# A change to a kernel

A Trainium2 kernel in Tile for eight cores. Each change is traced through the code before it is run; then its result is given, and at the end why.

## The inputs

From the reference program:

~~~python
kernel_name = 'mk_seq_preln_d1_jaxref_r8_29f8b2'
~~~

The reference program's inputs, by name, type and shape, before any split over the cores:

~~~text
L0_attn_x: bfloat16 [32, 256, 128]
L0_attn_in_proj_w: bfloat16 [512, 128]
L0_attn_conv_w: bfloat16 [256, 256, 4]
L0_attn_conv_b: bfloat16 [256]
L0_attn_dt_w: bfloat16 [256, 256]
L0_attn_dt_b: bfloat16 [256]
L0_attn_A_log: bfloat16 [256, 16]
L0_attn_D: bfloat16 [256]
L0_attn_B_w: bfloat16 [16, 256]
L0_attn_C_w: bfloat16 [16, 256]
L0_attn_out_w: bfloat16 [128, 256]
L0_ffn_sg_w: bfloat16 [256, 128]
L0_ffn_su_w: bfloat16 [256, 128]
L0_ffn_sd_w: bfloat16 [128, 256]
L0_ffn_router_w: bfloat16 [8, 128]
L0_ffn_routing_bias: bfloat16 [8]
L0_ffn_wg: bfloat16 [8, 256, 128]
L0_ffn_wu: bfloat16 [8, 256, 128]
L0_ffn_wd: bfloat16 [8, 128, 256]
~~~

## The kernel

This version passes the check below.

~~~python
import contextlib
import concourse.bass as bass
from concourse import mybir
from concourse.masks import make_identity
F32 = mybir.dt.float32
FR = mybir.dt.float32r
BF = mybir.dt.bfloat16
F16 = mybir.dt.float16
ALU = mybir.AluOpType
ACT = mybir.ActivationFunctionType
ENG = mybir.EngineType
PSUM = bass.MemoryType.PSUM
DRAM = bass.MemoryType.DRAM
GB = (1, 1, 1, 1)
B0 = (0, 1, 2, 3)
NG = len(GB)
S = 256
NS = 16
LOOK = 14
def input_shard_spec():
    return {"L0_attn_x": (("core_a", "core_b", "hbm"), None, None)}
def kernel(tc, ins, outs):
    nc = tc.nc
    out = outs[0]
    g_ = lambda n: ins["L0_attn_" + n]
    f_ = lambda n: ins["L0_ffn_" + n]
    x = g_("x")
    st = contextlib.ExitStack()
    with st:
        cp = st.enter_context(tc.tile_pool(name="const", bufs=1))
        wp = st.enter_context(tc.tile_pool(name="work", bufs=3))
        dp = st.enter_context(tc.tile_pool(name="dram", bufs=1, space=DRAM))
        psy = st.enter_context(tc.tile_pool(name="psy", bufs=1, space=PSUM))
        psb = st.enter_context(tc.tile_pool(name="psb", bufs=3, space=PSUM))
        psa = st.enter_context(tc.tile_pool(name="psa", bufs=1, space=PSUM))
        psm = st.enter_context(tc.tile_pool(name="psm", bufs=3, space=PSUM))
        def ps(name="pm", dt=F32, n=512):
            return psm.tile([128, n], dt, name=name, tag="pm")
        xs = [cp.tile([128, GB[g], 2, 128], BF, name=f"xs{g}") for g in range(NG)]
        def load_x(g):
            nc.sync.dma_start(out=xs[g][:].rearrange("k b p d -> k b (p d)"),
                              in_=x[B0[g]:B0[g] + GB[g]].rearrange("b (k p) d -> k b (p d)", p=2))
        cwb = wp.tile([128, 2, 2, 1024], BF, name="cwb", tag="wb", bufs=1)
        cw = cwb[:, 0]
        win = cp.tile([128, 4, 128], BF, name="win")
        dtw = cp.tile([128, 2, 256], BF, name="dtw")
        bcw = cp.tile([16, 2, 256], BF, name="bcw")
        alog = cp.tile([128, 2, NS], BF, name="alog")
        vec = cp.tile([128, 3, 2], BF, name="vec")
        outw = cp.tile([128, 256], BF, name="outw")
        rwn = cp.tile([8, 128], BF, name="rwn")
        rb = cp.tile([128, 8], BF, name="rb")
        wgT = cp.tile([128, 9, 256], BF, name="wgT")
        wuT = cp.tile([128, 9, 256], BF, name="wuT")
        wdT = cp.tile([128, 2, 9 * 128], BF, name="wdT")
        cwsrc = g_("conv_w")[:, :, :].rearrange("(o p) i k -> p o (i k)", p=128)
        nc.scalar.dma_start(out=cwb[:, 0, 0], in_=cwsrc[:, 0])
        nc.sync.dma_start(out=cwb[:, 0, 1], in_=cwsrc[:, 1])
        nc.scalar.dma_start(out=win[:], in_=g_("in_proj_w")[:, :].rearrange("(o p) d -> p o d", p=128))
        load_x(0)
        nc.scalar.dma_start(out=dtw[:], in_=g_("dt_w")[:, :].rearrange("(o p) i -> p o i", p=128))
        nc.sync.dma_start(out=bcw[:, 0], in_=g_("B_w")[:, :])
        nc.sync.dma_start(out=bcw[:, 1], in_=g_("C_w")[:, :])
        with nc.allow_non_contiguous_dma(reason="small"):
            for i, n in enumerate(("conv_b", "dt_b", "D")):
                nc.gpsimd.dma_start(out=vec[:, i, :], in_=g_(n)[:].rearrange("(o p) -> p o", p=128))
        nc.sync.dma_start(out=alog[:], in_=g_("A_log")[:, :].rearrange("(o p) n -> p o n", p=128))
        def ffn_loads():
            for g in range(1, NG):
                load_x(g)
            nc.sync.dma_start(out=outw[:], in_=g_("out_w")[:, :])
            nc.sync.dma_start(out=rwn[:], in_=f_("router_w")[:, :])
            nc.sync.dma_start(out=rb[:], in_=f_("routing_bias")[:].unsqueeze(0).to_broadcast([128, 8]))
            nc.sync.dma_start_transpose(out=wgT[:, 8], in_=f_("sg_w")[:, :])
            nc.sync.dma_start_transpose(out=wuT[:, 8], in_=f_("su_w")[:, :])
            nc.sync.dma_start_transpose(out=wdT[:, :, 1024:1152], in_=f_("sd_w")[:, :])
            for w_, dst in (("wg", wgT), ("wu", wuT)):
                nc.sync.dma_start_transpose(out=dst[:, 0:8].rearrange("p e i -> p (e i)"), in_=f_(w_)[:, :, :].flatten_outer_dims())
            nc.sync.dma_start_transpose(out=wdT[:, :, 0:1024], in_=f_("wd")[:, :, :].flatten_outer_dims())
        def late_loads():
            yield
            yield
            yield from clear_scratch(1)
            yield from clear_scratch(0)
        idf = cp.tile([128, 128], F32, name="idf")
        make_identity(nc, idf[:])
        idb = cp.tile([128, 128], BF, name="idb")
        idh = cp.tile([128, 128], F16, name="idh")
        idr = cp.tile([128, 128], FR, name="idr")
        nc.vector.tensor_copy(idb[:], idf[:])
        nc.vector.tensor_copy(idr[:], idf[:])
        nc.vector.tensor_copy(idh[:], idf[:])
        ones1 = cp.tile([128, 512], BF, name="ones1")
        nc.vector.memset(ones1[:], 1.0)
        eps1 = cp.tile([128, 128], BF, name="eps1")
        nc.vector.memset(eps1[:], 1e-6 / 128)
        nhalf = cp.tile([128, 4], F32, name="nhalf")
        nc.gpsimd.memset(nhalf[:], -0.5)
        xT = [cp.tile([128, GB[g], S + 4], FR, name=f"xT{g}") for g in range(NG)]
        for g in range(NG):
            nc.gpsimd.memset(xT[g][:].bitcast(F32), 0.0)
        vecf = cp.tile([128, 3, 2], F32, name="vecf")
        nc.vector.tensor_copy(vecf[:], vec[:])
        dtb2 = cp.tile([128, 2], F32, name="dtb2")
        nc.vector.tensor_scalar(out=dtb2[:], in0=vecf[:, 1], scalar1=0.5, scalar2=None, op0=ALU.mult)
        A = cp.tile([128, 2, NS], F32, name="A")
        nc.scalar.activation(A[:], alog[:], ACT.Exp)
        nc.vector.tensor_scalar(out=A[:], in0=A[:], scalar1=-0.5, scalar2=None, op0=ALU.mult)
        diagD = cp.tile([128, 2, 128], FR, name="diagD")
        cwT = cwb[:, 1].rearrange("p a (k o) -> p a k o", k=4)
        Wc = cp.tile([128, 4, 256], FR, name="Wc")
        dtwT = cp.tile([128, 2, 256], FR, name="dtwT")
        wzT = cp.tile([128, 256], FR, name="wzT")
        bT = cp.tile([128, 2, 16], FR, name="bT")
        cT = cp.tile([128, 2, 128], FR, name="cT")
        nc.gpsimd.memset(cT[:].bitcast(F32), 0.0)
        def prep_mamba():
            cwv = cw.rearrange("p o (i k) -> p o i k", k=4)
            for it in range(2):
                pt = ps("pt", BF, 1024)
                for o in range(2):
                    for k in range(4):
                        c = (k * 2 + o) * 128
                        nc.tensor.transpose(pt[:, c:c + 128], cwv[:, o, it * 128:(it + 1) * 128, k], idb[:])
                d = cwT[:, it].rearrange("p k o -> p (k o)")
                nc.scalar.copy(out=d[:, 0:512], in_=pt[:, 0:512])
                nc.vector.tensor_copy(d[:, 512:1024], pt[:, 512:1024])
            for kk in range(2):
                pc = ps()
                for k2 in range(2):
                    k = kk * 2 + k2
                    for it in range(2):
                        nc.tensor.matmul(pc[:, k2 * 256:(k2 + 1) * 256], lhsT=win[:, it, :], rhs=cwT[:, it, k, :],
                                         start=(it == 0), stop=(it == 1))
                d = Wc[:, kk * 2:kk * 2 + 2].rearrange("p k o -> p (k o)")
                if kk == 0:
                    nc.scalar.copy(out=d, in_=pc[:])
                else:
                    nc.vector.tensor_copy(d, pc[:])
        def prep_mamba2():
            pt = ps("pt", BF, 1024)
            for it in range(2):
                for o in range(2):
                    c = (it * 2 + o) * 128
                    nc.tensor.transpose(pt[:, c:c + 128], dtw[:, o, it * 128:(it + 1) * 128], idb[:])
            for it in range(2):
                for s in range(2):
                    c = 512 + (it * 2 + s) * 16
                    nc.tensor.transpose(pt[:, c:c + 16], bcw[:, s, it * 128:(it + 1) * 128], idb[0:16, 0:16])
            nc.vector.tensor_copy(dtwT[:].rearrange("p a b -> p (a b)"), pt[:, 0:512])
            bcv = pt[:, 512:576].rearrange("p (a s n) -> p a s n", a=2, s=2)
            nc.scalar.copy(out=bT[:], in_=bcv[:, :, 0, :])
            nc.scalar.copy(out=cT[:, :, 0:16], in_=bcv[:, :, 1, :])
        def prep_z():
            pt = ps("pt", BF, 1024)
            for o in range(2):
                nc.tensor.transpose(pt[:, o * 128:128 + o * 128], win[:, 2 + o, :], idb[:])
            nc.scalar.copy(out=wzT[:], in_=pt[:, 0:256])
            for o in range(2):
                nc.vector.tensor_scalar(out=diagD[:, o, :], in0=idf[:], scalar1=vecf[:, 2, o:o + 1], scalar2=None, op0=ALU.mult)
        outwT = cp.tile([128, 2, 128], FR, name="outwT")
        rwT = cp.tile([128, 8], F32, name="rwT")
        def prep_ffn():
            pt = ps("pt", BF, 1024)
            for it in range(2):
                nc.tensor.transpose(pt[:, it * 128:it * 128 + 128], outw[:, it * 128:it * 128 + 128], idb[:])
            nc.tensor.transpose(pt[:, 256:264], rwn[:], idb[0:8, 0:8])
            yield
            nc.scalar.mul(out=outwT[:].rearrange("p a b -> p (a b)"), in_=pt[:, 0:256], mul=0.5)
            nc.scalar.copy(out=rwT[:], in_=pt[:, 256:264])
            yield
        TT = [GB[g] * S for g in range(NG)]
        u = [cp.tile([128, 2, TT[g]], FR, name=f"u{g}") for g in range(NG)]
        dt = [cp.tile([128, 2, TT[g]], F32, name=f"dt{g}") for g in range(NG)]
        sz = [cp.tile([128, 2, TT[g]], F32, name=f"sz{g}") for g in range(NG)]
        dtuT = [cp.tile([128, 2 * GB[g], 256], FR, name=f"dtuT{g}") for g in range(NG)]
        BT = [cp.tile([128, 8, 2, 2], FR, name=f"BT{g}") for g in range(NG)]
        drow = [dp.tile([16, TT[g]], F16, name=f"drow{g}") for g in range(NG)]
        dw = [dp.tile([8, TT[g]], F16, name=f"dw{g}") for g in range(NG)]
        zt = cp.tile([128, 512], F32, name="zt")
        nc.gpsimd.memset(zt[:], 0.0)
        dsc = [dp.tile([128, 32 * 128], F32, name=f"dsc{i}") for i in range(2)]
        def clear_scratch(i):
            for c in range(4):
                nc.sync.dma_start(out=dsc[i][:, 1024 * c:1024 * c + 1024].rearrange("p (c f) -> p c f", c=2),
                                  in_=zt[:].unsqueeze(1).to_broadcast([128, 2, 512]))
                yield
        def scatter_b(g):
            v = dsc[g % 2][:]
            with nc.allow_non_contiguous_dma(reason="diagonal"):
                nc.sync.dma_start(out=bass.AP(v.tensor, v.offset, [[32 * 128 + 1, 128], [128, 32]]),
                                  in_=BT[g][:].rearrange("p q j n -> p (q j n)").bitcast(F32))
        mine = [cp.tile([128, GB[g], 2, 128], BF, name=f"mine{g}") for g in range(NG)]
        Cb = [None] * NG
        ev_all = []
        CQ = 2
        def ln_stats(g, src, name):
            nt = 2 * GB[g]
            stt = wp.tile([128, nt, 6], F32, name=f"st{name}", tag="st")
            mv = wp.tile([128, nt, 2], F32, name=f"mv{name}", tag="mv")
            for i in range(nt):
                nc.vector.bn_stats(out=stt[:, i, :], in_=src(i))
            for i in range(nt):
                nc.vector.bn_aggr(out=mv[:, i, :], in_=stt[:, i, :])
            rs = wp.tile([128, nt], F32, name=f"rs{name}", tag="rs")
            nc.vector.tensor_scalar(out=rs[:], in0=mv[:, :, 1], scalar1=1e-5, scalar2=None, op0=ALU.add)
            nc.gpsimd.tensor_tensor(out=rs[:], in0=rs[:], in1=nhalf[:, 0:nt], op=ALU.pow)
            return mv, rs
        def ln_apply(g, src, dst, st_, eng):
            mv, rs = st_
            for i in range(2 * GB[g]):
                eng.tensor_scalar(out=dst[:, i, :], in0=src(i), scalar1=mv[:, i, 0:1], scalar2=rs[:, i:i + 1],
                                        op0=ALU.subtract, op1=ALU.mult)
        def front_x(g):
            nb, nt = GB[g], 2 * GB[g]
            src = lambda i: xs[g][:, i // 2, i % 2, :]
            st_ = ln_stats(g, src, f"a{g}")
            yield
            xl = wp.tile([128, nt, 128], FR, name=f"xl{g}", tag="xl", bufs=1)
            ln_apply(g, src, xl, st_, nc.gpsimd if g else nc.vector)
            yield
            pt = ps()
            for i in range(nt):
                nc.tensor.matmul(pt[:, i * 128:(i + 1) * 128], lhsT=xl[:, i, :], rhs=idr[:], start=True, stop=True)
            yield
            ptv = pt[:, 0:nt * 128].rearrange("d (b p k) -> d b k p", b=nb, p=2)
            nc.scalar.copy(out=xT[g][:, :, 4:S + 4].rearrange("d b (k p) -> d b k p", p=2), in_=ptv)
        def load_c(g):
            q = len(Cb[g])
            if q < NS // CQ:
                t = wp.tile([128, CQ, TT[g]], F16, name=f"Cb{g}_{q}", tag="Cb", bufs=8)
                nc.sync.dma_start(out=t[:], in_=drow[g][CQ * q:CQ * q + CQ, :].unsqueeze(0).to_broadcast([128, CQ, TT[g]]))
                Cb[g].append(t)
        def front(g):
            nb, nt, T = GB[g], 2 * GB[g], TT[g]
            pus = []
            for o in range(2):
                pu = ps()
                for k in range(4):
                    nc.tensor.matmul(pu[:, 0:T], lhsT=Wc[:, k, o * 128:(o + 1) * 128],
                                     rhs=xT[g][:, :, 1 + k:1 + k + S], start=(k == 0), stop=(k == 3))
                pus.append(pu)
            yield
            for o in range(2):
                nc.scalar.activation(u[g][:, o, :], pus[o][:, 0:T], ACT.Identity, bias=vecf[:, 0, o:o + 1])
            pds = []
            for o in range(2):
                pd = ps()
                for it in range(2):
                    nc.tensor.matmul(pd[:, 0:T], lhsT=dtwT[:, it, o * 128:(o + 1) * 128], rhs=u[g][:, it, :], start=(it == 0), stop=(it == 1))
                pds.append(pd)
            pb = ps()
            for i in range(nt):
                for it in range(2):
                    nc.tensor.matmul(pb[:, i * 16:(i + 1) * 16], lhsT=u[g][:, it, i * 128:(i + 1) * 128], rhs=bT[:, it, :],
                                     start=(it == 0), stop=(it == 1))
            yield
            dth = wp.tile([128, 2, T], F32, name=f"dth{g}", tag="t4", bufs=2)
            for o in range(2):
                nc.scalar.activation(dth[:, o, :], pds[o][:, 0:T], ACT.Tanh, scale=0.5, bias=dtb2[:, o:o + 1])
            nc.scalar.mul(out=BT[g][:].rearrange("p q j n -> p j q n"), in_=pb[:, 0:nt * 16].rearrange("p (j q n) -> p j q n", j=2, n=2), mul=0.5)
            pc = ps()
            for it in range(2):
                nc.tensor.matmul(pc[:, 0:T], lhsT=cT[:, it, :], rhs=u[g][:, it, :], start=(it == 0), stop=(it == 1))
            yield
            nc.vector.tensor_scalar(out=dt[g][:], in0=dth[:], scalar1=1.0, scalar2=2e-4, op0=ALU.add, op1=ALU.max)
            crow = wp.tile([16, T], F16, name=f"crow{g}", tag="th", bufs=3)
            nc.scalar.copy(out=crow[:], in_=pc[0:16, 0:T])
            Cb[g] = []
            if g:
                scatter_b(g)
            else:
                nc.sync.dma_start(out=drow[g][:], in_=crow[:])
                for q in range(8):
                    load_c(g)
            dtu = wp.tile([128, 2, T], FR, name=f"dtu{g}", tag="t4", bufs=2)
            nc.vector.tensor_tensor(out=dtu[:], in0=dt[g][:], in1=u[g][:].bitcast(F32), op=ALU.mult)
            for o in range(2):
                nc.vector.memset(dt[g][:, o].rearrange("p (b t) -> p b t", t=S)[:, :, 0:1], 1e30)
            pts = []
            for h in range(nb):
                pt = ps()
                for i2 in range(2):
                    for o in range(2):
                        c = (i2 * 2 + o) * 128
                        nc.tensor.matmul(pt[:, c:c + 128], lhsT=dtu[:, o, (2 * h + i2) * 128:(2 * h + i2 + 1) * 128], rhs=idr[:],
                                         start=True, stop=True)
                pts.append(pt)
            yield
            for h in range(nb):
                nc.scalar.copy(out=dtuT[g][:, 2 * h:2 * h + 2, :].rearrange("p a d -> p (a d)"), in_=pts[h][:])
            if g:
                nc.sync.dma_start(out=drow[g][:], in_=crow[:])
                yield
        def zpath(g):
            T = TT[g]
            pzs = []
            for o in range(2):
                pz = ps()
                nc.tensor.matmul(pz[:, 0:T], lhsT=wzT[:, o * 128:(o + 1) * 128], rhs=xT[g][:, :, 4:S + 4], start=True, stop=True)
                pzs.append(pz)
            yield
            th = wp.tile([128, 2, T], F32, name="thz", tag="t4", bufs=2)
            for o in range(2):
                nc.scalar.activation(th[:, o], pzs[o][:, 0:T], ACT.Tanh, scale=0.5)
            yield
            for o in range(2):
                nc.vector.scalar_tensor_tensor(out=sz[g][:, o, :], in0=th[:, o], scalar=1.0, in1=pzs[o][:, 0:T], op0=ALU.add, op1=ALU.mult)
            yield
        def units(g):
            return [(g, q, o, b) for q in range(NS // 2) for o in range(2) for b in range(GB[g])]
        allu = [q for g in range(NG) for q in units(g)]
        atile = {}
        def exp_unit(i):
            g, q, o, b = allu[i]
            nb = GB[g]
            if b == 0 and (nb == 2 or o == 0):
                t = wp.tile([128, 2, 2, S], F32, name="a", tag="a", bufs=LOOK // 2 + 1)
                if nb == 2:
                    for j in range(2):
                        nc.scalar.activation(t[:, :, j, :], dt[g][:, o, :].rearrange("p (b t) -> p b t", b=nb), ACT.Exp,
                                             scale=A[:, o, 2 * q + j:2 * q + j + 1])
                    for b2 in range(2):
                        atile[(g, q, o, b2)] = t[:, b2]
                else:
                    for o2 in range(2):
                        for j in range(2):
                            nc.scalar.activation(t[:, o2, j, :], dt[g][:, o2, :], ACT.Exp, scale=A[:, o2, 2 * q + j:2 * q + j + 1])
                        atile[(g, q, o2, 0)] = t[:, o2]
        diag = {}
        Yt = {}
        def diag_unit(g, q):
            t = wp.tile([128, 2, 2, 128], FR, name="diag", tag="diag", bufs=5)
            if g == 0:
                nc.gpsimd.affine_select(out=t[:], in_=BT[g][:, q].bitcast(F32).unsqueeze(3).to_broadcast([128, 2, 2, 128]),
                                        pattern=[[0, 2], [0, 2], [-1, 128]],
                                        compare_op=ALU.is_equal, fill=0.0, base=0, channel_multiplier=1)
            else:
                nc.sync.dma_start(out=t[:].rearrange("p a b t -> p (a b t)").bitcast(F32), in_=dsc[g % 2][:, 512 * q:512 * q + 512])
            diag[(g, q)] = t
        def start_y(g):
            for b in range(GB[g]):
                t = psy.tile([128, 512], F32, name=f"Y{g}_{b}", tag="Y")
                Yt[(g, b)] = t
                for o in range(2):
                    nc.tensor.matmul(t[:, o * S:(o + 1) * S], lhsT=diagD[:, o, :], rhs=u[g][:, o, b * S:(b + 1) * S], start=(o == 0), stop=False,
                                     skip_group_check=True)
        pbt, hct = {}, {}
        DV = lambda i: (i % 3 == 2 if i < 16 else i % 11 == 10) or i >= len(allu) - 2
        def prod_b(i):
            g, q, o, b = allu[i]
            if (g, q) not in diag:
                diag_unit(g, q)
            dg = diag[(g, q)]
            pb = psb.tile([128, 2, 2, 128], F32, name="pb", tag="pb")
            pbt[i] = pb
            nc.tensor.matmul(pb[:], lhsT=eps1[:], rhs=ones1[:], start=True, stop=False, skip_group_check=True)
            for j in range(2):
                nc.tensor.matmul(pb[:, :, j, :], lhsT=dtuT[g][:, 2 * b + j, o * 128:(o + 1) * 128], rhs=dg[:, 2 * b + j, :, :],
                                 start=False, stop=(j == 1), skip_group_check=True)
        def scan_unit(i):
            g, q, o, b = allu[i]
            while len(Cb[g]) < min(NS // CQ, q + 4):
                load_c(g)
            dv = DV(i)
            h = wp.tile([128, 2, S], F16 if dv else F32, name="h", tag="h")
            nc.vector.tensor_tensor_scan(out=h[:].rearrange("p a t -> p (a t)"), data0=atile[(g, q, o, b)].rearrange("p a t -> p (a t)"),
                                         data1=pbt.pop(i)[:].rearrange("p a j t -> p (a j t)"), initial=0.0, op0=ALU.mult, op1=ALU.add)
            hC = wp.tile([128, 2, S], F16 if dv else FR, name="hC", tag="hC", bufs=4)
            eng = nc.vector if dv else nc.gpsimd
            eng.tensor_tensor(out=hC[:], in0=h[:], in1=Cb[g][q][:, :, b * S:(b + 1) * S], op=ALU.mult)
            hct[i] = hC
        def add_y(i):
            g, q, o, b = allu[i]
            hC = hct.pop(i)
            for j in range(2):
                nc.tensor.matmul(Yt[(g, b)][:, o * S:(o + 1) * S], lhsT=idh[:] if DV(i) else idr[:], rhs=hC[:, j, :],
                                 start=False, stop=(q == NS // 2 - 1 and j == 1), skip_group_check=True)
        def top2(g, pp):
            nt = 2 * GB[g]
            nc.vector.tensor_scalar(out=pp[:], in0=pp[:], scalar1=0.5, scalar2=0.5, op0=ALU.mult, op1=ALU.add)
            m8 = wp.tile([128, nt, 8], F32, name=f"m8{g}", tag="m8")
            for i in range(nt):
                nc.vector.max(out=m8[:, i, :], in_=pp[:, i, :])
            ssum = wp.tile([128, nt], F32, name=f"ssum{g}", tag="ssum")
            nc.vector.tensor_tensor(out=ssum[:], in0=m8[:, :, 0], in1=m8[:, :, 1], op=ALU.add)
            nc.vector.memset(m8[:, :, 2:8], -1.0)
            rep = wp.tile([128, nt, 8], F32, name=f"rep{g}", tag="rep")
            for i in range(nt):
                nc.vector.match_replace(out=rep[:, i, :], in_to_replace=m8[:, i, :], in_values=pp[:, i, :], imm_value=0.0)
            rsum = wp.tile([128, nt], F32, name=f"rsum{g}", tag="rsum")
            nc.vector.reciprocal(rsum[:], ssum[:])
            nc.vector.tensor_tensor(out=pp[:], in0=pp[:], in1=rep[:], op=ALU.subtract)
            wv = wp.tile([128, nt, 8], F16, name=f"wv{g}", tag="wv")
            nc.vector.tensor_tensor(out=wv[:], in0=pp[:], in1=rsum[:].unsqueeze(2).to_broadcast([128, nt, 8]), op=ALU.mult)
            return wv
        def finish(g, acc, x1):
            nc.vector.tensor_tensor(out=mine[g][:].rearrange("k b p d -> k (b p) d"), in0=acc[:], in1=x1[:], op=ALU.add)
            nb, tail = GB[g], g == NG - 1
            if not ev_all:
                ev_all.append(cp.tile([128, 8 * 4 * 256], BF, name="every"))
            every = ev_all[0][:, 2048 * B0[g]:2048 * (B0[g] + nb)].rearrange("k (r b f) -> k r b f", r=8, b=nb)
            mv_ = mine[g][:].rearrange("k b p d -> k (b p d)")
            ev = every.rearrange("k r b f -> k r (b f)")
            with tc.collective(replica_groups=[list(range(8))], shared_outs=[ev], sems=1) as cc:
                (recv,) = cc.sems
                inc = cc.remote_dma_broadcast_einops(ev, mv_, remote_sem=recv, repeat="R p f -> S p R f")
                cc.wait_inc(recv, inc, acquire=[ev])
            ov = out[:, :, :].rearrange("(r b) (k p) d -> k r b (p d)", b=4, p=2)
            for b in range(nb):
                if tail:
                    for hf in range(2):
                        (nc.sync if hf else nc.scalar).dma_start(out=ov[:, 4 * hf:4 * hf + 4, B0[g] + b, :], in_=every[:, 4 * hf:4 * hf + 4, b, :])
                else:
                    nc.sync.dma_start(out=ov[:, :, B0[g] + b, :], in_=every[:, :, b, :])
        def post_tail(g):
            T, nt = S, 2
            yz = wp.tile([128, 2, 2, 128], FR, name=f"yz{g}", tag="t4", bufs=2)
            for o in range(2):
                nc.vector.tensor_tensor(out=yz[:, o].rearrange("q p k -> q k p"),
                                        in0=Yt[(g, 0)][:, o * S:(o + 1) * S].rearrange("q (k p) -> q k p", p=2),
                                        in1=sz[g][:, o, :].rearrange("q (k p) -> q k p", p=2), op=ALU.mult)
            px = ps()
            for i in range(nt):
                for o in range(2):
                    nc.tensor.matmul(px[:, i * 128:(i + 1) * 128], lhsT=yz[:, o, i, :], rhs=outwT[:, o, :], start=(o == 0), stop=(o == 1))
            yield
            x1 = wp.tile([128, nt, 128], F32, name=f"x1_{g}", tag="x1", bufs=2)
            nc.vector.tensor_tensor(out=x1[:].rearrange("k i d -> k (i d)"), in0=px[:, 0:nt * 128],
                                    in1=xs[g][:].rearrange("k b p d -> k (b p d)"), op=ALU.add)
            st_ = ln_stats(g, lambda i: x1[:, i, :], f"b{g}")
            yield
            xt = wp.tile([128, nt, 128], F32, name=f"xt{g}", tag="th", bufs=3)
            ln_apply(g, lambda i: x1[:, i, :], xt, st_, nc.vector if g == NG - 1 else nc.gpsimd)
            if g < NG - 1:
                yield
            pt = ps()
            for i in range(nt):
                nc.tensor.transpose(pt[:, i * 128:(i + 1) * 128], xt[:, i, :], idf[:])
            yield
            xtF = wp.tile([128, T], F32, name=f"xtF{g}", tag="th", bufs=3)
            nc.vector.tensor_copy(xtF[:], pt[:, 0:T])
            xtT = wp.tile([128, T], F16, name=f"xtT{g}", tag="xtT", bufs=2)
            nc.scalar.copy(out=xtT[:], in_=pt[:, 0:T])
            pr = ps()
            for i in range(nt):
                nc.tensor.matmul(pr[:, i * 8:(i + 1) * 8], lhsT=xtF[:, i * 128:(i + 1) * 128], rhs=rwT[:], start=True, stop=True)
            lg = wp.tile([128, nt, 8], F32, name=f"lg{g}", tag="lg")
            nc.vector.tensor_tensor(out=lg[:], in0=pr[:, 0:nt * 8].rearrange("p (a b) -> p a b", b=8), in1=rb[:].unsqueeze(1).to_broadcast([128, nt, 8]), op=ALU.add)
            order = [8] + list(range(8))
            sgb = [wp.tile([128, 4, 512], F16, name=f"sgb{c}", tag="a", bufs=LOOK // 2 + 1) for c in range(3)]
            sgt = [sgb[q // 4][:, q % 4] for q in range(9)]
            def gate(q):
                pg = ps()
                for it in range(2):
                    nc.tensor.matmul(pg[:, it * T:(it + 1) * T], lhsT=wgT[:, order[q], it * 128:(it + 1) * 128], rhs=xtT[:], start=True, stop=True)
                nc.scalar.activation(sgt[q], pg[:], ACT.Silu)
            acc = psa.tile([128, nt, 128], F32, name=f"acc{g}", tag="acc")
            hht = {}
            xws = []
            def up(q, rhs, direct):
                pu = psb.tile([128, 512], F32, name="puy", tag="pb")
                for it in range(2):
                    nc.tensor.matmul(pu[:, it * T:(it + 1) * T], lhsT=wuT[:, order[q], it * 128:(it + 1) * 128], rhs=rhs, start=True, stop=True)
                hh = wp.tile([128, 512], F16, name="hh", tag="hh", bufs=3)
                hht[q] = hh
                if direct:
                    nc.vector.tensor_tensor(out=hh[:], in0=sgt[q], in1=pu[:], op=ALU.mult)
                else:
                    us = wp.tile([128, 512], F16, name="us", tag="us")
                    nc.scalar.copy(out=us[:], in_=pu[:])
                    nc.vector.tensor_tensor(out=hh[:], in0=sgt[q], in1=us[:], op=ALU.mult)
            def upx(q):
                up(q, xws[(q - 1) // 2][:, (q - 1) % 2], q % 2 == 1)
            def down(q):
                hh = hht.pop(q)
                for it in range(2):
                    for i in range(nt):
                        nc.tensor.matmul(acc[:, i, :], lhsT=hh[:, it * T + i * 128:it * T + (i + 1) * 128],
                                         rhs=wdT[:, it, order[q] * 128:(order[q] + 1) * 128],
                                         start=(q == 0 and it == 0 and i == 0), stop=(q == 8 and it == 1), skip_group_check=True)
            def scale2(c):
                pw = (psm if c % 2 else psy).tile([128, 2, T], F32, name="pwb", tag="pm" if c % 2 else "Y")
                for j in range(2):
                    for i in range(nt):
                        nc.tensor.matmul(pw[:, j, i * 128:(i + 1) * 128], lhsT=wv[:, i, 2 * c + j:2 * c + j + 1].to_broadcast([128, 128]),
                                         rhs=idh[:], start=True, stop=True)
                xw = wp.tile([128, 2, T], F16, name=f"xw{g}", tag="xwt", bufs=4)
                xb = xtT[:].unsqueeze(1).to_broadcast([128, 2, T])
                if c < 2:
                    nc.vector.tensor_tensor(out=xw[:], in0=xb, in1=pw[:], op=ALU.mult)
                else:
                    pws = wp.tile([128, 2, T], F16, name="pws", tag="us")
                    nc.scalar.copy(out=pws[:], in_=pw[:])
                    nc.vector.tensor_tensor(out=xw[:], in0=xb, in1=pws[:], op=ALU.mult)
                xws.append(xw)
            gate(0)
            gate(1)
            pp = wp.tile([128, nt, 8], F32, name=f"pp{g}", tag="pp")
            nc.scalar.activation(pp[:], lg[:], ACT.Tanh, scale=0.5)
            up(0, xtT[:], True)
            gate(2)
            gate(3)
            wv = top2(g, pp)
            down(0)
            gate(4)
            scale2(0)
            scale2(1)
            gate(5)
            upx(1)
            upx(2)
            gate(6)
            scale2(2)
            upx(3)
            down(1)
            upx(4)
            down(2)
            gate(7)
            scale2(3)
            upx(5)
            down(3)
            gate(8)
            upx(6)
            down(4)
            upx(7)
            down(5)
            upx(8)
            down(6)
            down(7)
            down(8)
            finish(g, acc, x1)
            yield
        def post(g):
            nb, nt, T = GB[g], 2 * GB[g], TT[g]
            tail = g == NG - 1
            yz = wp.tile([128, 2, nb, 2, 128], FR, name=f"yz{g}", tag="t4", bufs=2)
            for b in range(nb):
                for o in range(2):
                    nc.vector.tensor_tensor(out=yz[:, o, b].rearrange("q p k -> q k p"),
                                            in0=Yt[(g, b)][:, o * S:(o + 1) * S].rearrange("q (k p) -> q k p", p=2),
                                            in1=sz[g][:, o, b * S:(b + 1) * S].rearrange("q (k p) -> q k p", p=2), op=ALU.mult)
            px = ps()
            for i in range(nt):
                for o in range(2):
                    nc.tensor.matmul(px[:, i * 128:(i + 1) * 128], lhsT=yz[:, o, i // 2, i % 2, :], rhs=outwT[:, o, :],
                                     start=(o == 0), stop=(o == 1))
            yield
            x1 = wp.tile([128, nt, 128], F32, name=f"x1_{g}", tag="x1", bufs=2)
            nc.vector.tensor_tensor(out=x1[:].rearrange("k i d -> k (i d)"), in0=px[:, 0:nt * 128],
                                    in1=xs[g][:].rearrange("k b p d -> k (b p d)"), op=ALU.add)
            st_ = ln_stats(g, lambda i: x1[:, i, :], f"b{g}")
            yield
            xt = wp.tile([128, nt, 128], F32, name=f"xt{g}", tag="th", bufs=3)
            ln_apply(g, lambda i: x1[:, i, :], xt, st_, nc.vector if g == NG - 1 else nc.gpsimd)
            if g < NG - 1:
                yield
            pt = ps()
            for i in range(nt):
                nc.tensor.transpose(pt[:, i * 128:(i + 1) * 128], xt[:, i, :], idf[:])
            yield
            xtF = wp.tile([128, T], F32, name=f"xtF{g}", tag="th", bufs=3)
            nc.vector.tensor_copy(xtF[:], pt[:, 0:T])
            xtT = wp.tile([128, T], F16, name=f"xtT{g}", tag="xtT", bufs=2)
            nc.scalar.copy(out=xtT[:], in_=pt[:, 0:T])
            pr = ps()
            for i in range(nt):
                nc.tensor.matmul(pr[:, i * 8:(i + 1) * 8], lhsT=xtF[:, i * 128:(i + 1) * 128], rhs=rwT[:], start=True, stop=True)
            yield
            lg = wp.tile([128, nt, 8], F32, name=f"lg{g}", tag="lg")
            nc.vector.tensor_tensor(out=lg[:], in0=pr[:, 0:nt * 8].rearrange("p (a b) -> p a b", b=8), in1=rb[:].unsqueeze(1).to_broadcast([128, nt, 8]), op=ALU.add)
            yield
            pp = wp.tile([128, nt, 8], F32, name=f"pp{g}", tag="pp")
            nc.scalar.activation(pp[:], lg[:], ACT.Tanh, scale=0.5)
            yield
            wv = top2(g, pp)
            if not tail:
                pw = ps("pw", F16, 1024)
                for i in range(nt):
                    nc.tensor.transpose(pw[0:8, i * 128:(i + 1) * 128], wv[:, i, :], idh[:])
                yield
            xw = {}
            if not tail:
                wrow = wp.tile([8, T], F16, name=f"wrow{g}", tag="wrow", bufs=1)
                nc.scalar.copy(out=wrow[:], in_=pw[0:8, 0:T])
                nc.sync.dma_start(out=dw[g][:], in_=wrow[:])
                wb = wp.tile([128, 8, T], F16, name=f"wb{g}", tag="wb", bufs=1)
                for q in range(2):
                    nc.sync.dma_start(out=wb[:, 4 * q:4 * q + 4, :], in_=dw[g][4 * q:4 * q + 4, :].unsqueeze(0).to_broadcast([128, 4, T]))
            def scale(e):
                t = wp.tile([128, T], F16, name=f"xw{g}", tag="xw", bufs=4)
                if tail:
                    pw = psb.tile([128, 512], F32, name="pwb", tag="pb")
                    for i in range(nt):
                        nc.tensor.matmul(pw[:, i * 128:(i + 1) * 128], lhsT=wv[:, i, e:e + 1].to_broadcast([128, 128]), rhs=idh[:], start=True, stop=True)
                    nc.vector.tensor_tensor(out=t[:], in0=xtT[:], in1=pw[:, 0:T], op=ALU.mult)
                else:
                    nc.gpsimd.tensor_tensor(out=t[:], in0=xtT[:], in1=wb[:, e, :], op=ALU.mult)
                xw[e] = t
            if not tail:
                for _ in range(2):
                    yield
            acc = psa.tile([128, nt, 128], F32, name=f"acc{g}", tag="acc")
            order = [8] + list(range(8))
            fu = [(e, (0, 1)) for e in order] if nb == 1 else [(e, (it,)) for e in order for it in range(2)]
            pgu, hht, sgu = {}, {}, {}
            def up(q):
                e, its = fu[q]
                pg = ps()
                pu = psy.tile([128, 512], F32, name="puy", tag="Y") if tail else ps()
                rhs_u = xtT[:] if e == 8 else xw[e][:]
                for c, it in enumerate(its):
                    nc.tensor.matmul(pg[:, c * T:(c + 1) * T], lhsT=wgT[:, e, it * 128:(it + 1) * 128], rhs=xtT[:], start=True, stop=True)
                for c, it in enumerate(its):
                    nc.tensor.matmul(pu[:, c * T:(c + 1) * T], lhsT=wuT[:, e, it * 128:(it + 1) * 128], rhs=rhs_u, start=True, stop=True)
                pgu[q] = (pg, pu)
            def gate(q):
                pg, pu = pgu.pop(q)
                sg = wp.tile([128, 512], F16, name="sg", tag="sg")
                nc.scalar.activation(sg[:], pg[:], ACT.Silu)
                if tail and q % 2 == 0:
                    sgu[q] = (sg, pu)
                else:
                    us = wp.tile([128, 512], F16, name="us", tag="us")
                    nc.scalar.copy(out=us[:], in_=pu[:])
                    sgu[q] = (sg, us)
            def mul(q):
                hh = wp.tile([128, 512], F16, name="hh", tag="hh", bufs=3)
                a_, b_ = sgu.pop(q)
                nc.vector.tensor_tensor(out=hh[:], in0=a_[:], in1=b_[:], op=ALU.mult)
                hht[q] = hh
            def down(q):
                e, its = fu[q]
                hh = hht.pop(q)
                for c, it in enumerate(its):
                    for i in range(nt):
                        nc.tensor.matmul(acc[:, i, :], lhsT=hh[:, c * T + i * 128:c * T + (i + 1) * 128], rhs=wdT[:, it, e * 128:(e + 1) * 128],
                                         start=(q == 0 and c == 0 and i == 0), stop=(q == len(fu) - 1 and it == 1), skip_group_check=True)
            scale(0)
            yield
            scale(1)
            up(0)
            yield "burst"
            for q in range(len(fu) + 2):
                if q < len(fu):
                    gate(q)
                if 1 <= q <= len(fu):
                    mul(q - 1)
                if q + 3 < len(fu) and fu[q + 3][0] not in xw:
                    scale(fu[q + 3][0])
                if q + 1 < len(fu):
                    up(q + 1)
                if q >= 2:
                    down(q - 2)
                yield "end" if q == len(fu) - 1 else None
            finish(g, acc, x1)
            yield
        def drain(gen):
            for _ in gen:
                pass
        st.enter_context(tc.manual_schedule(engines={ENG.Activation, ENG.SP}))
        if True:
            ffn_loads()
            prep_mamba()
            drain(front_x(0))
            prep_mamba2()
            drain(front(0))
            prep_z()
            ll = late_loads()
            next(ll)
        with tc.manual_schedule(engines={ENG.PE, ENG.DVE, ENG.Pool}):
            lim = [len(units(0))]
            nxt = [0]
            bursting = set()
            def fronts():
                yield from zpath(0)
                for g in range(1, NG):
                    yield from front_x(g)
                    yield from front(g)
                    yield ("front", g)
                    yield from zpath(g)
            def prep():
                for _ in range(4):
                    yield
                yield from prep_ffn()
            streams = [[fronts(), None], [prep(), None]]
            def step_streams():
                for s_ in list(streams):
                    try:
                        r = next(s_[0])
                    except StopIteration:
                        streams.remove(s_)
                        continue
                    if isinstance(r, tuple):
                        lim[0] += len(units(r[1]))
                    elif r == "burst":
                        bursting.add(s_[1])
                    elif r == "end":
                        bursting.discard(s_[1])
            def pump(upto):
                while nxt[0] < min(upto, lim[0]):
                    exp_unit(nxt[0])
                    nxt[0] += 1
            def ensure(k):
                while lim[0] <= k:
                    step_streams()
                pump(k + 1)
            NU = len(allu)
            fresh = None
            i = 0
            pump(4)
            for k in range(3):
                prod_b(k)
            start_y(0)
            for g in range(NG):
                for k in range(len(units(g))):
                    ensure(i)
                    scan_unit(i)
                    if i + 3 < NU:
                        ensure(i + 3)
                        prod_b(i + 3)
                    if i + 4 < NU and lim[0] > i + 4:
                        g2, q2 = allu[i + 4][:2]
                        while len(Cb[g2]) < min(NS // CQ, q2 + 2):
                            load_c(g2)
                    if i + 8 < NU and lim[0] > i + 8 and allu[i + 8][:2] not in diag:
                        diag_unit(*allu[i + 8][:2])
                    if g > 0 and k == 0:
                        add_y(i - 1)
                    elif g > 0 and k == 1:
                        p = post(g - 1)
                        next(p)
                        fresh = [p, g - 1]
                    elif g > 0 and k == 2:
                        start_y(g)
                        add_y(i - 2)
                        add_y(i - 1)
                    elif i >= 1:
                        add_y(i - 1)
                    i += 1
                    next(ll, None)
                    step_streams()
                    if g == NG - 1 and bursting:
                        step_streams()
                    if fresh:
                        streams.insert(0, fresh)
                        fresh = None
                    if not bursting:
                        pump(min(i + min(LOOK, 5 + i // 3), nxt[0] + 2))
            add_y(i - 1)
            streams.insert(0, [post_tail(NG - 1), NG - 1])
            while streams:
                step_streams()
~~~

## The check

Each version is built for the chip and then run in the instruction-level simulator with its race detector on. The run must end, and the outputs must be finite and agree with the reference within bounds. A version can fail by a data race, a semaphore race, a deadlock, NaN or inf, wrong values, a read of memory that it has not written, or a refusal by the build. The simulator fills memory that was never written with NaN and refuses most reads of bytes that still belong to an earlier tile. Tile gives a tile its slot at its first write; tiles of one tag take their slots in the order in which the code first writes them, while other ready work may be reordered; a deadlock over slots is found when the kernel is built.

## Change 1, to the kernel above

~~~diff
--- before.py
+++ after.py
@@ -363,7 +363,7 @@
             while len(Cb[g]) < min(NS // CQ, q + 4):
                 load_c(g)
             dv = DV(i)
-            h = wp.tile([128, 2, S], F16 if dv else F32, name="h", tag="h")
+            h = wp.tile([128, 2, S], F16 if dv else F32, name="h", tag="h", bufs=4)
             nc.vector.tensor_tensor_scan(out=h[:].rearrange("p a t -> p (a t)"), data0=atile[(g, q, o, b)].rearrange("p a t -> p (a t)"),
                                          data1=pbt.pop(i)[:].rearrange("p a j t -> p (a j t)"), initial=0.0, op0=ALU.mult, op1=ALU.add)
             hC = wp.tile([128, 2, S], F16 if dv else FR, name="hC", tag="hC", bufs=4)
@@ -597,7 +597,7 @@
                     nc.gpsimd.tensor_tensor(out=t[:], in0=xtT[:], in1=wb[:, e, :], op=ALU.mult)
                 xw[e] = t
             if not tail:
-                for _ in range(2):
+                for _ in range(3):
                     yield
             acc = psa.tile([128, nt, 128], F32, name=f"acc{g}", tag="acc")
             order = [8] + list(range(8))
~~~

### Trace

1. The diff, hunk by hunk.
 - Hunk 1: tag `h` in `wp` goes from 3 to 4 slots of 2·256·4 = 2048 bytes per partition. Shapes and indices stay.
 - Hunk 2: non-tail `post` yields three times rather than twice after the `wb` loads. This moves the later steps of posts 0, 1 and 2: `scale`, `up`, `gate`, `down` and `finish`, which use tags `xw`, `pm`, `sg`, `us`, `hh` and `acc`.

2. Hunk 1, space. Const tiles come to about 91,200 bytes (`every` 16,384; `u`, `dt`, `sz`, `dtuT` 8,192 each; the FFN weights 13,824). Work tags come to about 104,400 with the fourth `h` slot (`a` 32,768; `diag` 10,240; `h`, `hC`, `Cb`, `wb` 8,192 each). The sum is about 195,600, against the roughly 208 KiB (212,992) that the Trainium skill's SBUF page gives as usable. More than 5 KiB remains.

3. Hunk 1, lifetime. `h` is written by the scan on DVE and read by the `hC` multiply in the same call. Only that site uses the tag, so an extra slot only loosens waits. Closed by `in0=h[:]`, the only read.

4. Hunk 2, base count. Each group has 8·2·1 = 16 units, with one `step_streams()` per unit. `next(p)` at k=1 consumes the `px` yield. Then k=2 is x1/stats, k=3 `ln_apply`, k=4 `pt`, k=5 `pr`, k=6 `lg`, k=7 `pp`, k=8 `pw`. The new loop uses k=9, 10, 11; `scale(0)` is at 12 and "burst" at 13. Before, the burst was at 12. `fronts()` reaches its last ("front", 3) at step 35, so `ensure` never adds a step.

5. `wb` (1 slot): post 1's last read, `scale(7)` at q=5, now comes at group 3, k=1. Post 2 writes `wb` at k=8 there. `xw`, `wrow`, `xtT` and `x1` have similar distance between posts 0 to 2. `acc` between posts 0 and 1: post 0 finishes at k=9 of group 2 and post 1 first writes `acc` at its q=2, in group 3. These hold.

6. Does the last group still finish post 2 before the tail needs `acc`? There, `if g == NG - 1 and bursting:` adds a second step. In the original, post 1 bursts at group 2 k=12 and runs q=0,1,2 at k=13..15. In group 3 it runs q=3,4 at k=0; q=5,6 at k=1; q=7,8 at k=2. Post 2 gets two steps at k=2, so its burst and q=0 come at k=11, q=1,2 at 12, q=3,4 at 13, q=5,6 at 14, q=7,8 at 15. After the loop the rounds are: tail 1 with q=9, tail 2 with q=10, tail 3 with `finish(2)`, then tail 4. The original just fits.

7. The changed version: post 1 bursts at group 2 k=13, with q=0,1 at k=14,15. Group 3: q=2,3 at k=0; q=4,5 at k=1; q=6,7 at k=2, so post 2 again takes two steps there. At k=3 q=8 yields "end" in the first call and no second call follows. Post 2 then has `pr` at k=4, `lg` 5, `pp` 6, `pw` 7, the three waits at 8, 9, 10, `scale(0)` 11, burst and q=0 at 12, q=1,2 at 13, q=3,4 at 14, q=5,6 at 15.

8. Rounds after the loop, with `streams.insert(0, [post_tail(NG - 1), NG - 1])` putting the tail first: round 1 is tail 1 then q=7; round 2 tail 2 then q=8; round 3 tail 3 then q=9. Round 4 is tail 4, then q=10. `finish(2)` follows in round 5. `post_tail` has just three yields before its long body, so tail 4 contains every `gate`, `up`, `down` and `finish(3)`.

9. What does tail 4 need? `acc = psa.tile(..., tag="acc")` comes from `psa`, opened with `bufs=1`. Its first write is the matmul of `down(0)`. Post 2's `acc` still holds the slot: its `down(8)` is issued at q=10 and its read, `in0=acc[:]` in `finish(2)`, in round 5. PE and DVE are under `tc.manual_schedule(engines={ENG.PE, ENG.DVE, ENG.Pool})`, so they keep the code's order. On PE, tail `down(0)` waits for a release that needs post 2's `down(8)`, which stands behind it on PE. On DVE, `finish(2)` stands behind tail multiplies that need later PE work. The cycle is closed, and the fourth `h` slot does not touch it.

10. The extra step is absorbed for posts 0 and 1. For post 2 it removes the whole margin of one round. The cycle depends on issue order alone, so it is met on every schedule, and building should expose it as a slot deadlock over `acc` before any value is computed. Space and the other tags show no competing fault. Forecast: deadlock.

Verdict before the run: it deadlocks (chance of passing: 3 in 100).

### Result

The version deadlocked.

~~~text
concourse.bass_interp.DeadlockException: Deadlock detected!
Tile acc3_2229 (needed by I-2268, InstMatmult from kernel.py::479) is waiting for a slot of tag 'acc' of pool 'psa' (bufs=1); all of that tag's slots are held by acc2_2005.
If the tiles on a line above must be live at the same time, raise bufs= for their tag or give some of them another tag.
Core 0, ins I-2269, InstMatmult from kernel.py::479 deadlocked waiting for instruction I-2268, InstMatmult from kernel.py::479 to start in instruction I-2269
Core 0, ins I-2270, InstMatmult from kernel.py::479 deadlocked waiting for instruction I-2269, InstMatmult from kernel.py::479 to start in instruction I-2270
Core 0, ins I-2273, InstMatmult from kernel.py::456 deadlocked waiting for instruction I-2271, InstMatmult from kernel.py::479 to start in instruction I-2273
Core 0, ins I-2274, InstMatmult from kernel.py::456 deadlocked waiting for instruction I-2273, InstMatmult from kernel.py::456 to start in instruction I-2274
Core 0, ins I-2275, InstActivation from kernel.py::457 deadlocked waiting for instruction I-2274, InstMatmult from kernel.py::456 to complete in instruction I-2275
Core 0, ins I-2275, InstActivation from kernel.py::457 deadlocked waiting for instruction I-2273, InstMatmult from kernel.py::456 to complete in instruction I-2275
Core 0, ins I-2277, InstMatmult from kernel.py::486 deadlocked waiting for instruction I-2274, InstMatmult from /opt
~~~

## Trying a fix

Steps 8 and 9 found this: acc3_2229 at I-2268 is the tail's `down(0)`, and acc2_2005 is post 2's, still unread by `finish(2)`. Post 2 must gain two steps before `post_tail` enters; `psa` cannot grow, since its pools already fill all eight banks.

~~~diff
--- before.py
+++ after.py
@@ -748,4 +748,6 @@
                         pump(min(i + min(LOOK, 5 + i // 3), nxt[0] + 2))
             add_y(i - 1)
+            for _ in range(2):
+                step_streams()
             streams.insert(0, [post_tail(NG - 1), NG - 1])
             while streams:
~~~

The two new rounds issue q=7 and q=8. Tail rounds 1 and 2 then carry q=9 and q=10, round 3 `finish(2)`, and round 4 finds `acc` read in code order, as in the original. Both hunks of the change stay, no space is added, and the unit loop is untouched. A second fault over another tag at the tail is the remaining risk, but from q=9 on the interleaving is the original's, so it is small. Chance of passing: 93 in 100.

The patched version passed the check.

The pass confirms that two rounds before `post_tail` suffice with both hunks kept, though it was not run on a chip. The patch cures the fault: `finish(2)` is issued before the tail's `down(0)`. It gives up issuing q=7 and q=8 among the tail's first steps. It rests on a fixed count. Two more yields in `post_tail` ahead of its long body would be another place to mend, which was not run. A wait on the engine there would not help, since post 2's `down(8)` would still stand behind it on PE.

## Why change 1 failed

A one-slot tag under a fixed engine order passes on only if no remaining use of the old tile stands behind the new tile's first write, either in an engine's order or through what it waits for. Issuing the old tile's last use first is the sure way to have that. The code gives both conditions: `bufs=1` on `psa` and the `manual_schedule` call that names PE and DVE. Before the change only the round count protected the lines: `finish(2)` came in round 3 after the loop and the tail's body in round 4, with nothing else to keep them in that order. The added yield delays post 2's burst by one unit, and a unit of that burst in the last group issues two steps, so `finish(2)` slips by two rounds, to round 5.

On a chip. The build stops while the instructions are being ordered, so no program exists and nothing reaches a chip.

The trace in hindsight. Steps 6 to 9 decided it, and they hold: the run stopped at the tail's first write of `acc`, with post 2's tile in the slot. Step 4's "step 35" holds when counted from 0. Step 5's "similar distance" for `xw`, `wrow`, `xtT` and `x1` was asserted without counts; the patched version keeps the three yields and passes, so none of these tags hid a fault. The fourth `h` slot also stays in the patched version, so step 2 was right that it fits.

To carry over. When a yield is added to one of several interleaved generators under a fixed engine order, recount the round in which each earlier user of a one-slot tag is finished against the round in which the next user first writes it, including the rounds after the main loop.
